# A change to a kernel

A Trainium2 kernel in raw Bass. Each change is traced through the code before it is run; then its result is given, and at the end why.

## The inputs

From the reference program:

~~~python
kernel_name = 'mk_xattn_ffn_d1_seqx_r4_acd5a2'
~~~

The reference program's inputs, by name, type and shape:

~~~text
x: float32 [16, 256, 256]
ctx_1024: float32 [16, 256, 256]
L0_xattn_Wq: float32 [256, 256]
L0_xattn_Wk: float32 [256, 256]
L0_xattn_Wv: float32 [256, 256]
L0_xattn_Wo: float32 [256, 256]
L0_ffn_gate_w: float32 [2, 256]
L0_ffn_w1: float32 [2, 256, 1024]
L0_ffn_b1: float32 [2, 1024]
L0_ffn_w2: float32 [2, 1024, 256]
L0_ffn_b2: float32 [2, 256]
L0_ffn_sw1: float32 [256, 1024]
L0_ffn_sb1: float32 [1024]
L0_ffn_sw2: float32 [1024, 256]
L0_ffn_sb2: float32 [256]
~~~

## The kernel

This version passes the check below.

~~~python
from contextlib import ExitStack
import concourse.bass as bass
from concourse import mybir
ALU = mybir.AluOpType
ACT = mybir.ActivationFunctionType
AX_X = mybir.AxisListType.X
F32 = mybir.dt.float32
F32R = mybir.dt.float32r
BF16 = mybir.dt.bfloat16
P = 128
BATCH, SEQ, D = 16, 256, 256
HEADS, HD = 16, 16
PAIRS = HEADS // 2
BLOCK = 64
NBLK = SEQ // BLOCK
HIDDEN = 1024
EXPERTS = 3
DC = D // P
TT = SEQ // P
HT = HIDDEN // P
UNITS = EXPERTS * HT // 2
PAIR_UP = {0: 6, 3: 7, 6: 8}
PAIR_DOWN = {1: 5, 4: 6, 7: 7}
SCORE_STEPS = ((0,), (1, 2, 3), (4, 5, 6), (7, 8), (9, 10, 11), (12, 13), (14, 15))
EARLY_PIECES = 4
EPS = 1e-5
QSCALE = HD ** -0.5
SHIFT_ROW = 96
SROWS = 16
S_JOBS = [("s", j) for j in range(PAIRS * TT)]
ST_JOBS = [("st", j) for j in range(HEADS)]
NEXT_JOBS = [("xT", 0), ("k", 0), ("q", 0), ("v", 0)]
CYCLE = (S_JOBS + [("mT", 0)] + NEXT_JOBS[:3] + ST_JOBS
         + [("at", 0), ("wo", 0), ("x2T", 0), NEXT_JOBS[3], ("mk", 0)])
WORK_BANKS = 3
PROJ_ORDER = (1, 0, 2, 3)
STAGES, LATE_STAGES = 7, 3
SLOTS = [n % STAGES for n in range(2 * STAGES)] + [n % LATE_STAGES for n in range(10)]
BANK = {job: n % WORK_BANKS for n, job in enumerate(CYCLE)}
BANK["mk", 0] = WORK_BANKS - 1
EVACUATED = {"s": ("max_done", PAIRS * TT), "st": ("exp_done", HEADS), "mT": ("m_lo", 1), "at": ("at_lo", 1),
             "wo": ("x1_done", 1), "xT": ("xT_lo", 1), "q": ("q_lo", 1), "k": ("k_lo", 1), "v": ("v_copied", 1),
             "x2T": ("x2_lo", 1), "mk": ("mask_copied", 1)}
SEMS = (
    "ident_loaded indicator_loaded consts_loaded proj_loaded0 proj_loaded1 proj_loaded2 proj_loaded3 "
    "stage_loaded0 stage_loaded1 stage_loaded2 stage_loaded3 stage_loaded4 stage_loaded5 stage_loaded6 x_loaded res_loaded ctx_loaded first_q_bounced first_k_bounced q_bounced k_bounced q_spread k_spread "
    "m_bounced shift_spread out_done "
    "xT_full q_full k_full v_full s_full mT_full st_full pv_done o_full at_full wo_full x2T_full mk_full "
    "hid_full w2_done "
    "proj_hi xT_hi q_hi k_hi c_hi v_copied mT_hi exp_done at_hi x2_hi mask_copied relu_done stage_hi "
    "bias_summed consts_made ln1_step ln2_step gate_step ln1_done xT_lo q_lo k_lo max_done m_lo inverted t_done at_lo x1_done ln2_done "
    "diag_done x2_lo y_done proj_lo stage_lo_dve "
    "zeroed stage_lo_pool x2_step x2_masked veps1_done veps2_done rstd1_done rstd2_done c_lo hl_done x1b_done"
).split()
def R(ap):
    return ap.bitcast(F32R)
def xattn_ffn(nc, x, ctxT, wT, w1, w2, b1, b2, gate_w, ident, indicator, blocksum, headsum, out):
    with ExitStack() as ctx:
        def sb(name, shape, dt=F32):
            return ctx.enter_context(nc.sbuf_tensor(name, shape, dt))
        def ps(name, shape):
            return ctx.enter_context(nc.psum_tensor(name, shape, F32))
        sem = {name: ctx.enter_context(nc.semaphore(name)) for name in SEMS}
        wp_hi, wp_lo = sb("wp_hi", [P, 4, DC, D]), sb("wp_lo", [P, 4, DC, D])
        w1_hi, w1_lo = sb("w1_hi", [P, EXPERTS, DC, HIDDEN]), sb("w1_lo", [P, EXPERTS, DC, HIDDEN])
        w2_hi, w2_lo = sb("w2_hi", [P, EXPERTS * HT, D]), sb("w2_lo", [P, EXPERTS * HT, D])
        id32, id16, ones16 = sb("id32", [P, P]), sb("id16", [P, P], BF16), sb("ones16", [P, P], BF16)
        bias1 = sb("bias1", [P, EXPERTS * HT])
        bias2 = sb("bias2", [P, D])
        gate = sb("gate", [P, 2, D])
        bsum, hsum = sb("bsum", [P, 32]), sb("hsum", [P, NBLK, 32])
        xin, x1, x1b = (sb(n, [P, TT, D]) for n in ("xin", "x1", "x1b"))
        xhat = sb("xhat", [P, TT, D])
        ctx_in = sb("ctx_in", [P, DC, SEQ])
        c_hi, c_lo = sb("c_hi_t", [P, DC, SEQ]), sb("c_lo_t", [P, DC, SEQ])
        a_hi, a_lo = sb("a_hi_t", [P, DC, SEQ]), sb("a_lo_t", [P, DC, SEQ])
        T = sb("T", [P, PAIRS, SEQ])
        qn = T[:, 0:4, :].rearrange("p (part c) t -> p part c t", part=2)
        kn = T[:, 4:8, :].rearrange("p (part c) t -> p part c t", part=2)
        QP, KP = sb("QP", [P, PAIRS, SEQ]), sb("KP", [P, PAIRS, 2, SEQ])
        V = sb("V", [P, TT, HEADS, 32])
        PT = sb("PT", [P, 4, TT, SEQ])
        nmax = sb("nmax", [P, TT, HEADS * NBLK])
        mT = sb("mT", [P, 2, P])
        X2 = sb("X2", [P, EXPERTS, 2, DC, SEQ])
        maskT = sb("maskT", [P, SEQ])
        diag = sb("diag", [P, TT, P], BF16)
        h32, hh, hl = (sb(n, [P, 2, 2, SEQ]) for n in ("h32", "hh", "hl"))
        stats, mv, rstd = sb("stats", [P, 2, TT, 6]), sb("mv", [P, 2, TT, 2]), sb("rstd", [P, 2, TT])
        veps, eps, power = sb("veps", [P, 2, TT]), sb("eps", [P, TT]), sb("power", [P, TT])
        pause = sb("pause", [1, 1])
        gsc, mask = sb("gsc", [P, 2, TT]), sb("mask", [P, TT])
        work = ps("work", [P, WORK_BANKS, 512])
        nd = ps("nd", [P, 2, 2, SEQ])
        hid, acc = ps("hid", [P, 2, 2, SEQ]), ps("acc", [P, TT, D])
        scratch_q = nc.dram_tensor("scratch_q", [2, D, SEQ], F32, kind="Internal").ap()
        scratch_k = nc.dram_tensor("scratch_k", [2, D, SEQ], F32, kind="Internal").ap()
        scratch_m = nc.dram_tensor("scratch_m", [2, HEADS * NBLK, SEQ], F32, kind="Internal").ap()
        def w1_piece(w, n):
            e, c, half = n // 4, n // 2 % 2, n % 2
            return w[:, e, c, 512 * half:512 * half + 512]
        def w2_piece(w, n):
            return w[:, 2 * n:2 * n + 2, :]
        pieces = [(w1_piece(w1, n), w1_piece(w1_hi, n), w1_piece(w1_lo, n)) for n in range(12)]
        pieces += [(w2_piece(w2, n), w2_piece(w2_hi, n), w2_piece(w2_lo, n)) for n in range(12)]
        def stage(n, like):
            s = (h32[:, 0], h32[:, 1], x1b[:, :, :], *(PT[:, k] for k in range(4)))[SLOTS[n]]
            s = s.rearrange("p a t -> p (a t)")
            return s.rearrange("p (a b) -> p a b", a=2) if len(like.shape) == 3 else s
        def loaded(n):
            return sem[f"stage_loaded{SLOTS[n]}"], 16 * SLOTS[:n + 1].count(SLOTS[n])
        def by_vector(n):
            return n % 2 == 1 and n < 2 * STAGES
        def low_done(n):
            return (sem["stage_lo_dve" if by_vector(n) else "stage_lo_pool"],
                    sum(by_vector(m) == by_vector(n) for m in range(n + 1)))
        def unit_pieces(u):
            n = EARLY_PIECES + 2 * (u - 1)
            return range(n, min(n + 2, len(pieces))) if u else ()
        block = ctx.enter_context(nc.Block())
        @block.sync
        def _(sp):
            def load_x(n, first=False):
                if not first:
                    sp.wait_ge(sem["ln1_done"], n)
                sp.dma_start(xin[:, :, :], x[n].rearrange("(t p) d -> p t d", p=P)).then_inc(sem["x_loaded"], 16)
            def load_residual(n, first=False):
                if not first:
                    sp.wait_ge(sem["x1b_done"], n)
                sp.dma_start(x1[:, :, :], x[n].rearrange("(t p) d -> p t d", p=P)).then_inc(sem["res_loaded"], 16)
            def load_ctx(n, first=False):
                if not first:
                    sp.wait_ge(sem["c_lo"], n)
                sp.dma_start(ctx_in[:, :, :], ctxT[n].rearrange("(c p) t -> p c t", p=P)) \
                    .then_inc(sem["ctx_loaded"], 16)
            def bounce(n, part_done, parts, scratch, done):
                sp.wait_ge(sem[part_done], n + 1)
                sp.dma_start(scratch.rearrange("h (c p) t -> p h c t", p=P), parts).then_inc(sem[done], 16)
            def spread(bounced, q_bounced, k_bounced):
                sp.wait_ge(sem[k_bounced], bounced)
                for slot, part in enumerate((0, 0, 1)):
                    src = scratch_k[part].rearrange("(p s d) t -> s d p t", s=2, d=HD)
                    for s in range(2):
                        r = 48 * s + 16 * slot
                        sp.dma_start(KP[r:r + HD, :, s, :], src[s]).then_inc(sem["k_spread"], 16)
                sp.wait_ge(sem[q_bounced], bounced)
                for slot, part in enumerate((0, 1, 0)):
                    src = scratch_q[part].rearrange("(p s d) t -> s d p t", s=2, d=HD)
                    for s in range(2):
                        r = 48 * s + 16 * slot
                        sp.dma_start(QP[r:r + HD, :, :], src[s]).then_inc(sem["q_spread"], 16)
            def bounces(n):
                bounce(n, "k_lo", kn, scratch_k, "k_bounced")
                bounce(n, "q_lo", qn, scratch_q, "q_bounced")
            def shift(n):
                sp.wait_ge(sem["m_lo"], n + 1)
                rows = HEADS * NBLK
                for t in range(TT):
                    sp.dma_start(scratch_m[:, :, P * t:P * t + P].rearrange("h r q -> r h q"),
                                 mT[rows * t:rows * t + rows, :, :]).then_inc(sem["m_bounced"], 16)
                sp.wait_ge(sem["m_bounced"], 32 * n + 32)
                for part in range(2):
                    r = SHIFT_ROW + 8 * part
                    sp.dma_start(QP[r:r + 8, :, :], scratch_m[part].rearrange("(p r) t -> r p t", r=8)) \
                        .then_inc(sem["shift_spread"], 16)
            def store(n):
                sp.wait_ge(sem["y_done"], n + 1)
                sp.dma_start(out[n].rearrange("(t p) d -> p t d", p=P), x1b[:, :, :]).then_inc(sem["out_done"], 16)
            def iteration(i, ffn, more, last_load=False):
                shift(i)
                if more:
                    bounces(i + 1)
                if ffn:
                    load_residual(i)
                if more:
                    assert HEADS == 16
                    sp.wait_ge(sem["st_full"], 16 * (i + 1))
                    spread(16 * (i + 1), "q_bounced", "k_bounced")
                if more and not last_load:
                    load_ctx(i + 2)
                    load_x(i + 2)
                if ffn:
                    store(i - 1)
            def load_projection(n):
                w = PROJ_ORDER[n]
                sp.dma_start(PT[:, w], wT[w]).then_inc(sem[f"proj_loaded{n}"], 16)
            load_x(0, first=True)
            load_projection(0)
            load_ctx(0, first=True)
            sp.dma_start(id32[:, :], ident).then_inc(sem["ident_loaded"], 16)
            load_projection(1)
            load_projection(2)
            load_projection(3)
            sp.dma_start(x1[SHIFT_ROW:SHIFT_ROW + SROWS, :, :], indicator).then_inc(sem["indicator_loaded"], 16)
            for dst, src in ((bias1[:, :], b1), (bsum[:, :], blocksum), (hsum[:, :, :], headsum),
                             (gate[:, :, :], bass.AP(tensor=gate_w.tensor, offset=0, ap=[[0, P], [D, 2], [1, D]])),
                             (maskT[:, :], bass.AP(tensor=b2.tensor, offset=0, ap=[[0, P], [1, D]])),
                             (mT[:, :, :].rearrange("p a b -> p (a b)"), bass.AP(tensor=b2.tensor, offset=D, ap=[[0, P], [1, D]])),
                             (bias2[:, :], bass.AP(tensor=b2.tensor, offset=2 * D, ap=[[0, P], [1, D]]))):
                sp.dma_start(dst, src).then_inc(sem["consts_loaded"], 16)
            bounce(0, "k_lo", kn, scratch_k, "first_k_bounced")
            bounce(0, "q_lo", qn, scratch_q, "first_q_bounced")
            sp.wait_ge(sem["zeroed"], 6)
            spread(16, "first_q_bounced", "first_k_bounced")
            sp.wait_ge(sem["consts_made"], 1)
            load_residual(0, first=True)
            load_ctx(1)
            load_x(1)
            iteration(0, False, True)
            with sp.Fori(1, BATCH - 2) as i:
                iteration(i, True, True)
            iteration(BATCH - 2, True, True, last_load=True)
            iteration(BATCH - 1, True, False)
            store(BATCH - 1)
            sp.wait_ge(sem["out_done"], 16 * BATCH)
        @block.tensor
        def _(pe):
            def claim(i, job, more=True):
                same = [j for j in CYCLE if BANK[j] == BANK[job] and (more or j not in NEXT_JOBS)]
                at = same.index(job)
                before, iteration = (same[at - 1], i) if at else (same[-1], i - 1)
                name, count = EVACUATED[before[0]]
                n = iteration + 1 if before in NEXT_JOBS else iteration
                value = n * count + before[1] + 1
                if type(value) is not int or value > 0:
                    pe.wait_ge(sem[name], value)
                return work[:, BANK[job], :]
            def split_product(dst, stat, mov, first=True, last=True):
                steps = [(s, m) for c in range(len(stat)) for s, m in
                         ((stat[c][0], mov[c][0]), (stat[c][0], mov[c][1]), (stat[c][1], mov[c][0]))]
                for n, (s, m) in enumerate(steps):
                    mm = nc.tensor.matmul(dst, R(s), R(m), start=first and n == 0, stop=last and n == len(steps) - 1)
                return mm
            def front_xT(n, bank=None):
                bank = claim(n - 1, ("xT", 0)) if bank is None else bank
                pe.wait_ge(sem["ln1_done"], n + 1)
                for c in range(DC):
                    for t in range(TT):
                        mm = nc.tensor.transpose(bank[:, SEQ * c + P * t:SEQ * c + P * t + P],
                                                 xhat[:, t, P * c:P * c + P], id32[:, :])
                mm.then_inc(sem["xT_full"], 1)
            def front_project(n, name, w, src_hi, src_lo, ready, bank=None):
                bank = claim(n - 1, (name, 0)) if bank is None else bank
                pe.wait_ge(sem[ready], n + 1)
                for o in range(DC):
                    cols = slice(P * o, P * o + P)
                    mm = split_product(bank[:, SEQ * o:SEQ * o + SEQ],
                                       [(wp_hi[:, w, c, cols], wp_lo[:, w, c, cols]) for c in range(DC)],
                                       [(src_hi[:, c, :], src_lo[:, c, :]) for c in range(DC)])
                mm.then_inc(sem[f"{name}_full"], 1)
            def front_v(n, bank=None):
                bank = claim(n - 1, ("v", 0)) if bank is None else bank
                for t in range(TT):
                    rows = slice(P * t, P * t + P)
                    mm = split_product(bank[:, D * t:D * t + D],
                                       [(c_hi[:, c, rows], c_lo[:, c, rows]) for c in range(DC)],
                                       [(wp_hi[:, 2, c, :], wp_lo[:, 2, c, :]) for c in range(DC)])
                mm.then_inc(sem["v_full"], 1)
            def scores(i, j):
                bank = claim(i, ("s", j))
                if j == 0:
                    pe.wait_ge(sem["q_spread"], 96 * i + 96)
                    pe.wait_ge(sem["k_spread"], 96 * i + 96)
                t, p = j // PAIRS, j % PAIRS
                nc.tensor.matmul(bank, R(QP[0:SHIFT_ROW, p, P * t:P * t + P]), R(KP[0:SHIFT_ROW, p, :, :]),
                                 start=True, stop=True).then_inc(sem["s_full"], 1)
            def maxima(i):
                bank = claim(i, ("mT", 0))
                pe.wait_ge(sem["max_done"], PAIRS * TT * (i + 1))
                nc.tensor.transpose(bank[:, 0:P], nmax[:, :, :].rearrange("q t r -> q (t r)"), id32[:, :]) \
                    .then_inc(sem["mT_full"], 1)
            def scores_t(i, j, more):
                bank = claim(i, ("st", j), more)
                if j == 0:
                    pe.wait_ge(sem["shift_spread"], 32 * i + 32)
                p, s = j // 2, j % 2
                for t in range(TT):
                    mm = nc.tensor.matmul(bank[:, SEQ * t:SEQ * t + SEQ], R(KP[:, p, s, P * t:P * t + P]),
                                          R(QP[:, p, :]), start=True, stop=True)
                mm.then_inc(sem["st_full"], 1)
            def values(i, p):
                if p == 0:
                    pe.wait_ge(sem["v_copied"], i + 1)
                if p >= 2:
                    pe.wait_ge(sem["t_done"], PAIRS * i + p - 1)
                pe.wait_ge(sem["exp_done"], HEADS * i + 2 * p + 2)
                for kind in range(2):
                    for s in range(2):
                        for t in range(TT):
                            r = 32 * (2 * s + t)
                            mm = nc.tensor.matmul(nd[r:r + 32, p % 2, kind, :],
                                                  V[:, t, 2 * p + s, :] if kind == 0 else bsum[:, :],
                                                  PT[:, (2 * p + s) % 4, t, :], start=True, stop=True)
                mm.then_inc(sem["pv_done"], 1)
            def attention_out(i, more):
                bank = claim(i, ("at", 0), more).rearrange("p (c t) -> p c t", c=DC)
                pe.wait_ge(sem["t_done"], PAIRS * (i + 1))
                pairs = T[:, :, :].rearrange("p (c q) t -> p q c t", c=DC)
                for r in range(NBLK):
                    queries = slice(BLOCK * r, BLOCK * r + BLOCK)
                    for q in range(4):
                        mm = nc.tensor.matmul(bank[32 * q:32 * q + 32, :, queries], hsum[:, r, :],
                                              pairs[:, q, :, queries], start=True, stop=True)
                mm.then_inc(sem["at_full"], 1)
            def project_out(i, more):
                bank = claim(i, ("wo", 0), more)
                pe.wait_ge(sem["at_lo"], i + 1)
                for t in range(TT):
                    rows = slice(P * t, P * t + P)
                    mm = split_product(bank[:, D * t:D * t + D],
                                       [(a_hi[:, c, rows], a_lo[:, c, rows]) for c in range(DC)],
                                       [(wp_hi[:, 3, c, :], wp_lo[:, 3, c, :]) for c in range(DC)])
                mm.then_inc(sem["wo_full"], 1)
            def prep_tokens(i, more):
                bank = claim(i, ("x2T", 0), more)
                pe.wait_ge(sem["ln2_done"], i + 1)
                for c in range(DC):
                    for t in range(TT):
                        mm = nc.tensor.transpose(bank[:, SEQ * c + P * t:SEQ * c + P * t + P],
                                                 xhat[:, t, P * c:P * c + P], id32[:, :])
                mm.then_inc(sem["x2T_full"], 1)
            def prep_mask(i, more):
                bank = claim(i, ("mk", 0), more)
                pe.wait_ge(sem["diag_done"], i + 1)
                nc.tensor.matmul(bank[:, 0:SEQ], ones16[:, :], diag[:, :, :], start=True, stop=True) \
                    .then_inc(sem["mk_full"], 1)
            def ffn_up(n, u):
                if u == 0:
                    pe.wait_ge(sem["x2_lo"], n + 1)
                if u == HT // 2:
                    pe.wait_ge(sem["x2_masked"], n + 1)
                if u >= 2:
                    pe.wait_ge(sem["relu_done"], 2 * (UNITS * n + u - 1))
                for a in range(2):
                    e, t = (2 * u + a) // HT, (2 * u + a) % HT
                    cols = slice(P * t, P * t + P)
                    mm = split_product(hid[:, u % 2, a, :],
                                       [(w1_hi[:, e, c, cols], w1_lo[:, e, c, cols]) for c in range(DC)],
                                       [(X2[:, e, 0, c, :], X2[:, e, 1, c, :]) for c in range(DC)])
                mm.then_inc(sem["hid_full"], 1)
            def ffn_down(n, u):
                pe.wait_ge(sem["hl_done"], UNITS * n + u + 1)
                if u == 0 and type(n) is int and n > 0:
                    pe.wait_ge(sem["y_done"], n)
                for a in range(2):
                    for t in range(TT):
                        rows = slice(P * t, P * t + P)
                        for k, (h, w) in enumerate(((hh, w2_hi), (hh, w2_lo), (hl, w2_hi))):
                            mm = nc.tensor.matmul(acc[:, t, :], R(h[:, u % 2, a, rows]), R(w[:, 2 * u + a, :]),
                                                  start=(u == 0 and a == 0 and t == 0 and k == 0),
                                                  stop=(u == UNITS - 1 and a == 1 and k == 2),
                                                  skip_group_check=True)
                mm.then_inc(sem["w2_done"], 1)
            def iteration(i, ffn, more):
                def up(u):
                    if ffn:
                        ffn_up(i - 1, u)
                def down(u):
                    if ffn:
                        ffn_down(i - 1, u)
                for step, jobs in enumerate(SCORE_STEPS):
                    for j in jobs:
                        scores(i, j)
                    if step % 2 == 0:
                        up(step // 2 + 1)
                    else:
                        down(step // 2)
                maxima(i)
                down(3)
                if more:
                    front_xT(i + 1)
                up(5)
                if more:
                    front_project(i + 1, "k", 1, c_hi, c_lo, "c_lo")
                    front_project(i + 1, "q", 0, a_hi, a_lo, "xT_lo")
                down(4)
                if not more:
                    up(6)
                    down(5)
                scores_t(i, 0, more)
                scores_t(i, 1, more)
                for p in range(PAIRS):
                    if p in PAIR_UP and (more or p > 0):
                        up(PAIR_UP[p])
                    if p in PAIR_DOWN and (more or p > 1):
                        down(PAIR_DOWN[p])
                    if p + 1 < PAIRS:
                        scores_t(i, 2 * p + 2, more)
                        scores_t(i, 2 * p + 3, more)
                    values(i, p)
                up(9)
                down(8)
                attention_out(i, more)
                up(10)
                project_out(i, more)
                down(9)
                up(11)
                down(10)
                prep_tokens(i, more)
                if more:
                    front_v(i + 1)
                down(11)
                if not ffn:
                    pe.wait_ge(*low_done(2 * STAGES - 1))
                    pe.wait_ge(*low_done(len(pieces) - 1))
                ffn_up(i, 0)
                prep_mask(i, more)
            pe.wait_ge(sem["ident_loaded"], 16)
            front_xT(0, work[:, 2, :])
            pe.wait_ge(sem["proj_lo"], 1)
            front_project(0, "k", 1, c_hi, c_lo, "c_lo", nd[:, 1].rearrange("p a b -> p (a b)"))
            pe.wait_ge(sem["proj_lo"], 2)
            front_project(0, "q", 0, a_hi, a_lo, "xT_lo", nd[:, 0].rearrange("p a b -> p (a b)"))
            pe.wait_ge(sem["proj_lo"], 3)
            front_v(0, acc.rearrange("p a b -> p (a b)"))
            pe.wait_ge(sem["consts_made"], 1)
            for name in ("xT_lo", "q_lo", "k_lo", "v_copied"):
                pe.wait_ge(sem[name], 1)
            iteration(0, False, True)
            with pe.Fori(1, BATCH - 1) as i:
                iteration(i, True, True)
            iteration(BATCH - 1, True, False)
            for u in range(1, UNITS):
                ffn_up(BATCH - 1, u)
                ffn_down(BATCH - 1, u - 1)
            ffn_down(BATCH - 1, UNITS - 1)
        @block.scalar
        def _(act):
            def high(i, full, src, dst, done, scale=1.0):
                act.wait_ge(sem[full], i + 1)
                nc.scalar.activation(R(dst), src, ACT.Copy, scale=scale).then_inc(sem[done], 1)
            def work_bank(name, shape="p (c t) -> p c t"):
                return work[:, BANK[(name, 0)], :].rearrange(shape, c=2)
            def two(tensor):
                return tensor[:, :, :]
            def front_x(n, src_x=None):
                high(n, "xT_full", work_bank("xT") if src_x is None else src_x, two(a_hi), "xT_hi")
            def front_qk(n, src_q=None, src_k=None):
                high(n, "k_full", work_bank("k") if src_k is None else src_k, kn[:, 0], "k_hi")
                high(n, "q_full", work_bank("q") if src_q is None else src_q, qn[:, 0], "q_hi", QSCALE)
            def front_v(n, src_v=None):
                src_v = work_bank("v") if src_v is None else src_v
                act.wait_ge(sem["v_full"], n + 1)
                for b in range(2):
                    rows = slice(BLOCK * b, BLOCK * b + BLOCK)
                    last = nc.scalar.activation(V[rows, :, :, HD * b:HD * b + HD],
                                                src_v[rows].rearrange("p t (h d) -> p t h d", h=HEADS), ACT.Copy)
                last.then_inc(sem["v_copied"], 1)
            def context_high(n):
                act.wait_ge(sem["ctx_loaded"], 16 * n + 16)
                if type(n) is not int or n > 0:
                    act.wait_ge(sem["v_full"], n)
                nc.scalar.activation(R(c_hi[:, :, :]), ctx_in[:, :, :], ACT.Copy).then_inc(sem["c_hi"], 1)
            def split_high(n):
                act.wait_ge(*loaded(n))
                nc.scalar.activation(R(pieces[n][1]), stage(n, pieces[n][1]), ACT.Copy).then_inc(sem["stage_hi"], 1)
            def exps(i, j):
                act.wait_ge(sem["st_full"], HEADS * i + j + 1)
                if j % 2 == 0:
                    act.wait_ge(sem["pv_done"], PAIRS * i + max(j // 2 - 1, 0))
                nc.scalar.activation(PT[:, j % 4].rearrange("p t q -> p (t q)"), work[:, BANK[("st", j)], :],
                                     ACT.Exp).then_inc(sem["exp_done"], 1)
            def relu(n, u):
                act.wait_ge(sem["hid_full"], UNITS * n + u + 1)
                if u >= 2:
                    act.wait_ge(sem["hl_done"], UNITS * n + u - 1)
                    act.wait_ge(sem["w2_done"], UNITS * n + u - 1)
                for a in range(2):
                    k = 2 * u + a
                    for dst in (h32[:, u % 2, a, :], R(hh[:, u % 2, a, :])):
                        last = nc.scalar.activation(dst, hid[:, u % 2, a, :], ACT.Relu, bias=bias1[:, k:k + 1])
                    last.then_inc(sem["relu_done"], 1)
            def unit(i, u, ffn):
                if ffn:
                    relu(i - 1, u)
                else:
                    for n in unit_pieces(u):
                        split_high(n)
            def iteration(i, ffn, more):
                if more:
                    context_high(i + 1)
                for u in range(1, 4):
                    unit(i, u, ffn)
                high(i, "mT_full", work[:, BANK[("mT", 0)], 0:P], mT[:, 0, :], "mT_hi")
                unit(i, 4, ffn)
                if more:
                    front_x(i + 1)
                unit(i, 5, ffn)
                if more:
                    front_qk(i + 1)
                if not ffn:
                    act.wait_ge(*low_done(2 * STAGES - 1))
                    act.wait_ge(*low_done(2 * STAGES - 2))
                exps(i, 0)
                exps(i, 1)
                for p in range(PAIRS):
                    if p in PAIR_UP:
                        unit(i, PAIR_UP[p], ffn)
                    if p + 1 < PAIRS:
                        exps(i, 2 * p + 2)
                        exps(i, 2 * p + 3)
                unit(i, 9, ffn)
                high(i, "at_full", work_bank("at"), two(a_hi), "at_hi")
                unit(i, 10, ffn)
                unit(i, 11, ffn)
                act.wait_ge(sem["x2T_full"], i + 1)
                nc.scalar.activation(R(X2[:, 0, 0]), work_bank("x2T"), ACT.Copy).then_inc(sem["x2_hi"], 1)
                if more:
                    front_v(i + 1)
                relu(i, 0)
                act.wait_ge(sem["mk_full"], i + 1)
                nc.scalar.activation(maskT[:, :], work[:, BANK[("mk", 0)], 0:SEQ], ACT.Copy) \
                    .then_inc(sem["mask_copied"], 1)
            def projection_high(n):
                w = PROJ_ORDER[n]
                act.wait_ge(sem[f"proj_loaded{n}"], 16)
                nc.scalar.activation(R(wp_hi[:, w]), PT[:, w], ACT.Copy).then_inc(sem["proj_hi"], 1)
            projection_high(0)
            context_high(0)
            projection_high(1)
            front_x(0, work[:, 2, :].rearrange("p (c t) -> p c t", c=2))
            front_qk(0, nd[:, 0], nd[:, 1])
            projection_high(2)
            projection_high(3)
            act.wait_ge(sem["zeroed"], 6)
            front_v(0, acc[:, :, :])
            for n in range(EARLY_PIECES):
                split_high(n)
            iteration(0, False, True)
            with act.Fori(1, BATCH - 1) as i:
                iteration(i, True, True)
            iteration(BATCH - 1, True, False)
            for u in range(1, UNITS):
                relu(BATCH - 1, u)
        @block.vector
        def _(dve):
            def low(i, hi_done, src, hi, dst, done, scale=1.0):
                dve.wait_ge(sem[hi_done], i + 1)
                nc.vector.scalar_tensor_tensor(out=R(dst), in0=src, scalar=scale, in1=hi, op0=ALU.mult,
                                               op1=ALU.subtract).then_inc(sem[done], 1)
            def work_bank(name):
                return work[:, BANK[(name, 0)], :].rearrange("p (c t) -> p c t", c=2)
            def norm_stats(i, src, which):
                step = f"ln{which + 1}_step"
                for t in range(TT):
                    last = nc.vector.bn_stats(stats[:, which, t, :], src[:, t, :])
                last.then_inc(sem[step], 1)
                dve.wait_ge(sem[step], 2 * i + 1)
                nc.vector.memset(pause[0:1, :], 0.0)
                for t in range(TT):
                    last = nc.vector.bn_aggr(mv[:, which, t, :], stats[:, which, t, :])
                last.then_inc(sem[step], 1)
            def norm_apply(i, src, which):
                dve.wait_ge(sem[f"rstd{which + 1}_done"], i + 1)
                for t in range(TT):
                    last = nc.vector.tensor_scalar(xhat[:, t, :], src[:, t, :], mv[:, which, t, 0:1],
                                                   rstd[:, which, t:t + 1], ALU.subtract, ALU.mult)
                last.then_inc(sem[f"ln{which + 1}_done"], 1)
            def norm1_stats(n):
                dve.wait_ge(sem["x_loaded"], 16 * n + 16)
                norm_stats(n, xin, 0)
            def norm1_apply(n, first=False):
                if type(n) is not int or n > 1:
                    dve.wait_ge(sem["x2T_full"], n - 1)
                norm_apply(n, xin, 0)
            def front_xT(n, src=None):
                low(n, "xT_hi", work_bank("xT") if src is None else src, a_hi[:, :, :], a_lo[:, :, :], "xT_lo")
            def front_qk(n, src_q=None, src_k=None):
                low(n, "k_hi", work_bank("k") if src_k is None else src_k, kn[:, 0], kn[:, 1], "k_lo")
                low(n, "q_hi", work_bank("q") if src_q is None else src_q, qn[:, 0], qn[:, 1], "q_lo", QSCALE)
            def maximum(i, j):
                dve.wait_ge(sem["s_full"], PAIRS * TT * i + j + 1)
                t, p = j // PAIRS, j % PAIRS
                nc.vector.tensor_reduce(nmax[:, t, 8 * p:8 * p + 8],
                                        work[:, BANK[("s", j)], :].rearrange("q (b k) -> q b k", k=BLOCK),
                                        AX_X, ALU.max, negate=True).then_inc(sem["max_done"], 1)
            def divide(i, p):
                dve.wait_ge(sem["pv_done"], PAIRS * i + p + 1)
                nc.vector.reciprocal(T[:, p, :], nd[:, p % 2, 1, :]).then_inc(sem["inverted"], 1)
                dve.wait_ge(sem["inverted"], PAIRS * i + p + 1)
                nc.vector.tensor_tensor(T[:, p, :], nd[:, p % 2, 0, :], T[:, p, :], ALU.mult) \
                    .then_inc(sem["t_done"], 1)
            def residual(i):
                dve.wait_ge(sem["wo_full"], i + 1)
                dve.wait_ge(sem["res_loaded"], 16 * i + 16)
                nc.vector.tensor_tensor(x1[:, :, :], work_bank("wo"), x1[:, :, :], ALU.add) \
                    .then_inc(sem["x1_done"], 1)
            def norm2_stats(i):
                dve.wait_ge(sem["x1_done"], i + 1)
                norm_stats(i, x1, 1)
            def norm2_apply(i, more):
                if more:
                    dve.wait_ge(sem["xT_full"], i + 2)
                norm_apply(i, x1, 1)
            def gate_scores(i):
                dve.wait_ge(sem["ln2_done"], i + 1)
                for e in range(2):
                    for t in range(TT):
                        last = nc.vector.tensor_tensor_reduce(
                            out=PT[:, e, t, :], in0=xhat[:, t, :], in1=gate[:, e, :], scale=1.0, scalar=0.0,
                            op0=ALU.mult, op1=ALU.add, accum_out=gsc[:, e, t:t + 1])
                last.then_inc(sem["gate_step"], 1)
            def choose(i):
                dve.wait_ge(sem["gate_step"], 2 * i + 1)
                nc.vector.tensor_tensor(mask[:, :], gsc[:, 1, :], gsc[:, 0, :], ALU.is_gt) \
                    .then_inc(sem["gate_step"], 1)
                dve.wait_ge(sem["gate_step"], 2 * i + 2)
                for t in range(TT):
                    last = nc.vector.tensor_scalar(diag[:, t, :], id16[:, :], mask[:, t:t + 1], None, ALU.mult)
                last.then_inc(sem["diag_done"], 1)
            def shared_low(i):
                low(i, "x2_hi", work_bank("x2T"), X2[:, 0, 0], X2[:, 0, 1], "x2_lo")
            def finish(n):
                dve.wait_ge(sem["w2_done"], UNITS * n + UNITS)
                dve.wait_ge(sem["x1b_done"], n + 1)
                nc.vector.tensor_tensor(x1b[:, :, :], acc[:, :, :], x1b[:, :, :], ALU.add) \
                    .then_inc(sem["y_done"], 1)
            def split_low(n):
                dve.wait_ge(sem["stage_hi"], n + 1)
                _, hi, lo = pieces[n]
                nc.vector.tensor_tensor(R(lo), stage(n, lo), hi, ALU.subtract).then_inc(sem["stage_lo_dve"], 1)
            def unit(i, u, ffn):
                if not ffn:
                    for n in unit_pieces(u):
                        if by_vector(n):
                            split_low(n)
            def iteration(i, ffn, more):
                for u in range(4):
                    for j in range(4 * u, 4 * u + 4):
                        maximum(i, j)
                    unit(i, u, ffn)
                    if more and u == 1:
                        norm1_stats(i + 1)
                if more:
                    norm1_apply(i + 1)
                low(i, "mT_hi", work[:, BANK[("mT", 0)], 0:P], mT[:, 0, :], mT[:, 1, :], "m_lo")
                if more:
                    front_xT(i + 1)
                unit(i, 4, ffn)
                if more:
                    front_qk(i + 1)
                unit(i, 5, ffn)
                for p in range(PAIRS):
                    if p in PAIR_UP:
                        unit(i, PAIR_UP[p], ffn)
                    if p == 0:
                        dve.wait_ge(sem["q_bounced"], 16 * (i + more))
                        dve.wait_ge(sem["k_bounced"], 16 * (i + more))
                    divide(i, p)
                unit(i, 9, ffn)
                low(i, "at_hi", work_bank("at"), a_hi[:, :, :], a_lo[:, :, :], "at_lo")
                unit(i, 10, ffn)
                unit(i, 11, ffn)
                residual(i)
                norm2_stats(i)
                norm2_apply(i, more)
                gate_scores(i)
                shared_low(i)
                choose(i)
                if ffn:
                    finish(i - 1)
            def projection_low(n):
                w = PROJ_ORDER[n]
                dve.wait_ge(sem["proj_hi"], n + 1)
                nc.vector.tensor_tensor(R(wp_lo[:, w]), PT[:, w], wp_hi[:, w], ALU.subtract) \
                    .then_inc(sem["proj_lo"], 1)
            norm1_stats(0)
            norm1_apply(0)
            projection_low(0)
            projection_low(1)
            front_xT(0, work[:, 2, :].rearrange("p (c t) -> p c t", c=2))
            front_qk(0, nd[:, 0], nd[:, 1])
            projection_low(2)
            projection_low(3)
            dve.wait_ge(sem["indicator_loaded"], 16)
            dve.wait_ge(sem["consts_loaded"], 16 * 7)
            dve.wait_ge(sem["zeroed"], 6)
            rows = slice(SHIFT_ROW, SHIFT_ROW + SROWS)
            for s in range(2):
                nc.vector.tensor_copy(R(KP[rows, :, s, :]), x1[rows, s, None, :].to_broadcast([SROWS, PAIRS, SEQ]))
            nc.vector.tensor_copy(id16[:, :], id32[:, :])
            nc.vector.tensor_tensor(bias2[:, :], bias2[:, :], maskT[:, :], ALU.add).then_inc(sem["bias_summed"], 1)
            dve.wait_ge(sem["bias_summed"], 1)
            nc.vector.tensor_tensor(bias2[:, :], bias2[:, :], mT[:, :, :].rearrange("p a b -> p (a b)"), ALU.add) \
                .then_inc(sem["consts_made"], 1)
            for n in range(EARLY_PIECES):
                if by_vector(n):
                    split_low(n)
            iteration(0, False, True)
            with dve.Fori(1, BATCH - 1) as i:
                iteration(i, True, True)
            iteration(BATCH - 1, True, False)
            finish(BATCH - 1)
        @block.gpsimd
        def _(pool):
            def context_low(n):
                pool.wait_ge(sem["c_hi"], n + 1)
                nc.gpsimd.tensor_tensor(R(c_lo[:, :, :]), ctx_in[:, :, :], c_hi[:, :, :], ALU.subtract) \
                    .then_inc(sem["c_lo"], 1)
            def reciprocal_deviation(i, which):
                pool.wait_ge(sem[f"ln{which + 1}_step"], 2 * i + 2)
                nc.gpsimd.tensor_tensor(veps[:, which, :], mv[:, which, :, 1], eps[:, :], ALU.add) \
                    .then_inc(sem[f"veps{which + 1}_done"], 1)
                pool.wait_ge(sem[f"veps{which + 1}_done"], i + 1)
                nc.gpsimd.tensor_tensor(rstd[:, which, :], veps[:, which, :], power[:, :], ALU.pow) \
                    .then_inc(sem[f"rstd{which + 1}_done"], 1)
            def hidden_low(n, u):
                for a in range(2):
                    pool.wait_ge(sem["relu_done"], 2 * (UNITS * n + u) + a + 1)
                    last = nc.gpsimd.tensor_tensor(R(hl[:, u % 2, a]), h32[:, u % 2, a], hh[:, u % 2, a],
                                                   ALU.subtract)
                last.then_inc(sem["hl_done"], 1)
            shared, first, second = (X2[:, e].rearrange("p h c t -> p (h c) t") for e in range(EXPERTS))
            def second_input(i):
                pool.wait_ge(sem["x2_lo"], i + 1)
                pool.wait_ge(sem["mask_copied"], i + 1)
                nc.gpsimd.tensor_tensor(R(second), shared, maskT[:, None, :].to_broadcast([P, 2 * DC, SEQ]),
                                        ALU.mult).then_inc(sem["x2_step"], 1)
            def first_input(i):
                pool.wait_ge(sem["x2_step"], i + 1)
                nc.gpsimd.tensor_tensor(R(first), shared, second, ALU.subtract).then_inc(sem["x2_masked"], 1)
            def add_bias(i):
                pool.wait_ge(sem["x1_done"], i + 1)
                pool.wait_ge(sem["ln2_done"], i + 1)
                pool.wait_ge(sem["out_done"], 16 * i)
                nc.gpsimd.tensor_tensor(x1b[:, :, :], x1[:, :, :], bias2[:, None, :].to_broadcast([P, TT, D]),
                                        ALU.add).then_inc(sem["x1b_done"], 1)
            def load(n):
                if SLOTS[n] in SLOTS[:n]:
                    last = max(m for m in range(n) if SLOTS[m] == SLOTS[n])
                    pool.wait_ge(*low_done(last))
                elif SLOTS[n] >= 3:
                    pool.wait_ge(sem["proj_lo"], 4)
                pool.dma_start(stage(n, pieces[n][0]), pieces[n][0]).then_inc(loaded(n)[0], 16)
            def split_low(n):
                pool.wait_ge(sem["stage_hi"], n + 1)
                _, hi, lo = pieces[n]
                nc.gpsimd.tensor_tensor(R(lo), stage(n, lo), hi, ALU.subtract).then_inc(sem["stage_lo_pool"], 1)
            def split_and_load(n):
                if not by_vector(n):
                    split_low(n)
                if SLOTS[n] in SLOTS[n + 1:]:
                    load(SLOTS.index(SLOTS[n], n + 1))
            def beside(n, u):
                if u == 0:
                    second_input(n)
                if u == 1:
                    first_input(n)
                if u == 3:
                    add_bias(n)
            def iteration(i, ffn, more):
                for u in range(UNITS):
                    if ffn and u == UNITS - 1:
                        reciprocal_deviation(i, 1)
                    if ffn:
                        hidden_low(i - 1, u)
                        beside(i - 1, u)
                    else:
                        for n in unit_pieces(u):
                            split_and_load(n)
                    if more and u == 2:
                        reciprocal_deviation(i + 1, 0)
                        context_low(i + 1)
                if not ffn:
                    reciprocal_deviation(i, 1)
            nc.gpsimd.memset(power[:, :], -0.5).then_inc(sem["zeroed"], 1)
            nc.gpsimd.memset(eps[:, :], EPS).then_inc(sem["zeroed"], 1)
            nc.gpsimd.memset(KP[:, :, :, :], 0.0).then_inc(sem["zeroed"], 1)
            pool.wait_ge(sem["zeroed"], 3)
            reciprocal_deviation(0, 0)
            context_low(0)
            for n in range(LATE_STAGES):
                load(n)
            nc.gpsimd.memset(QP[:, :, :], 0.0).then_inc(sem["zeroed"], 1)
            nc.gpsimd.memset(V[:, :, :, :], 0.0).then_inc(sem["zeroed"], 1)
            nc.gpsimd.memset(ones16[:, :], 1.0).then_inc(sem["zeroed"], 1)
            for n in range(LATE_STAGES, STAGES):
                load(n)
            for n in range(EARLY_PIECES):
                split_and_load(n)
            iteration(0, False, True)
            with pool.Fori(1, BATCH - 1) as i:
                iteration(i, True, True)
            iteration(BATCH - 1, True, False)
            for u in range(UNITS):
                hidden_low(BATCH - 1, u)
                beside(BATCH - 1, u)
def kernel(**inputs):
    import numpy as np
    import concourse.bacc as bacc
    from concourse.bass_utils import run_bass_kernel_spmd
    def lay(a):
        return np.ascontiguousarray(a)
    def cols(w):
        w = np.asarray(w)
        return w.reshape(-1, P, w.shape[-1]).transpose(1, 0, 2)
    pattern_blocks, band = 8, 3
    seen = np.zeros((NBLK, NBLK), np.float32)
    for r in range(NBLK):
        for c in range(pattern_blocks):
            if abs(r - c) <= band:
                seen[r, min(c, NBLK - 1)] += 1
    part = np.arange(P)
    blocksum = (part[:, None] // BLOCK == np.arange(32)[None] // HD).astype(np.float32)
    same = ((part[:, None] // 64 == np.arange(32)[None] // HD)
            & (part[:, None] % HD == np.arange(32)[None] % HD))
    headsum = seen.T[part // HD % NBLK][:, :, None] * same[:, None, :]
    indicator = np.zeros((2, 2, NBLK, 2, SEQ), np.float32)
    for s in range(2):
        for b in range(NBLK):
            indicator[:, s, b, s, BLOCK * b:BLOCK * b + BLOCK] = 1.0
    w1 = [inputs["L0_ffn_sw1"], inputs["L0_ffn_w1"][0], inputs["L0_ffn_w1"][1]]
    w2 = [inputs["L0_ffn_sw2"], inputs["L0_ffn_w2"][0], inputs["L0_ffn_w2"][1]]
    b1 = [inputs["L0_ffn_sb1"], inputs["L0_ffn_b1"][0], inputs["L0_ffn_b1"][1]]
    b2 = [inputs["L0_ffn_sb2"], inputs["L0_ffn_b2"][0], inputs["L0_ffn_b2"][1]]
    arrays = {
        "x": lay(inputs["x"]),
        "ctxT": lay(np.asarray(inputs["ctx_1024"]).transpose(0, 2, 1)),
        "wT": lay(np.stack([cols(np.asarray(inputs[f"L0_xattn_W{n}"]).T) for n in "qkvo"])),
        "w1": lay(np.stack([cols(w) for w in w1], axis=1)),
        "w2": lay(np.concatenate([cols(w) for w in w2], axis=1)),
        "b1": lay(np.concatenate([np.asarray(b).reshape(-1, P).T for b in b1], axis=1)),
        "b2": lay(np.stack([np.asarray(b) for b in b2])),
        "gate_w": lay(inputs["L0_ffn_gate_w"]),
        "ident": np.eye(P, dtype=np.float32),
        "indicator": lay(indicator.reshape(SROWS, 2, SEQ)),
        "blocksum": lay(blocksum),
        "headsum": lay(headsum),
    }
    nc = bacc.Bacc("TRN2", target_bir_lowering=False, num_devices=1)
    args = [nc.dram_tensor(name, a.shape, F32, kind="ExternalInput").ap() for name, a in arrays.items()]
    out = nc.dram_tensor("out", (BATCH, SEQ, D), F32, kind="ExternalOutput").ap()
    xattn_ffn(nc, *args, out)
    r = run_bass_kernel_spmd(nc, [arrays], core_ids=[0])
    return r.results[0]["out"]
~~~

## The check

Each version is built for the chip and then run in the instruction-level simulator with its race detector on. The run must end, and the outputs must be finite and agree with the reference within bounds. A version can fail by a data race, a semaphore race, a deadlock, NaN or inf, wrong values, a read of memory that it has not written, or a refusal by the build. The simulator fills memory that was never written with NaN and refuses most reads of bytes that still belong to an earlier tile.

## Change 1, to the kernel above

~~~diff
--- before.py
+++ after.py
@@ -21,7 +21,7 @@
 UNITS = EXPERTS * HT // 2
 PAIR_UP = {0: 6, 3: 7, 6: 8}
 PAIR_DOWN = {1: 5, 4: 6, 7: 7}
-SCORE_STEPS = ((0,), (1, 2, 3), (4, 5, 6), (7, 8), (9, 10, 11), (12, 13), (14, 15))
+SCORE_STEPS = ((0,), (1, 2), (3, 4, 5), (6, 7), (8, 9, 10), (11, 12), (13, 14, 15))
 EARLY_PIECES = 4
 EPS = 1e-5
 QSCALE = HD ** -0.5
~~~

### Trace

1. The diff has one hunk, the constant `SCORE_STEPS`. It regroups the score jobs as (0), (1,2), (3,4,5), (6,7), (8,9,10), (11,12), (13,14,15). Only the tensor engine's `iteration` uses it. Touched: the position of `scores` (work banks 0-2, `s_full`) relative to `up` (`hid`, `hid_full`) and `down` (`acc`, `w2_done`). No shape or semaphore changes.

2. Is every job still issued once and in order? 1+2+3+2+3+2+3 = 16, ascending. There are still seven steps, so up1, down0, up2, down1, up3, down2, up4 keep their order. `claim` follows `CYCLE`, which is unchanged, so the work-bank claims match the issue order. This closes.

3. Which jobs moved? Job 3 now follows down0 (it preceded it); 6 follows up2; 8 follows down1; 11 follows up3; 13 follows down2. Every moved score is later, so any up/down after it lost whatever wait its `claim` supplied.

4. Could later scores deadlock? The Pool's `reciprocal_deviation(i + 1, 0)` needs `norm1_stats`, behind maxima 0-7, hence score 7. It stands after `hidden_low` of unit 2. On the tensor queue before score 7 stand up1, down0 and up2. down0 needs `hl_done` for unit 0, produced earlier on the Pool; up2 needs both relus of unit 0. down1 needs unit 1 and down2 needs unit 2, both ahead of that Pool wait. down3 comes after `maxima`. No cycle.

5. What orders down0's first write of `acc` after the previous reader? `finish(n)` reads it: `nc.vector.tensor_tensor(x1b[:, :, :], acc[:, :, :], ...).then_inc(sem["y_done"], 1)`. On the vector queue `finish(i - 1)` is the last instruction of iteration i. The guard in `ffn_down` is `if u == 0 and type(n) is int and n > 0: pe.wait_ge(sem["y_done"], n)`. Inside `Fori(1, BATCH - 1)` n is a loop value, so that wait is not emitted.

6. Before the change: score 3 sits on bank 0 (3 % 3) after score 0, so its claim waits `max_done` >= 16i + 1. `maximum(i, 0)` follows the previous iteration's `finish` on the vector queue, which the Trainium skill's PSUM page calls strict FIFO. Score 3 stood before down0, so that wait ordered `acc` implicitly.

7. After the change only scores 0, 1, 2 precede down0. Bank 0's last job in `CYCLE` is `v` (index 39): score 0 waits `v_copied`. Bank 1's last is `wo` (37, since `mk` is moved to bank 2): score 1 waits `x1_done` >= i. Bank 2's last is `mk`: score 2 waits `mask_copied` >= i. That last one implies `choose(i - 1)`, through `diag_done` and `mk_full`, but `finish(i - 2)` comes after `choose(i - 1)`.

8. Do other waits before down0 cover it? `q_spread` and `k_spread` come from the sync queue, where `spread` precedes `store`, the waiter on `y_done`. `hl_done` >= 12n + 1 needs `hidden_low(n, 0)`, behind `relu(n, 0)`; the Pool's last vector-derived wait before it is `ln2_step`, ahead of `finish`. The Pool's earlier `add_bias(i - 2)` waits `out_done` of 16(i - 2), which covers stores up to i - 3. up1 has no wait. None reaches `y_done` for i - 2.

9. Trips. i = 1: n = 0, no earlier `finish`; clean. i = 2: down0 of n = 1 writes `acc[:, 0, :]` with `start=True`, while `finish(0)` at the end of vector iteration 1 may still be reading `acc`. Middle trip i = 8: `finish(6)` against down0 of n = 7, likewise. Last, i = 15: n = 14 is an int, so `y_done` >= 14 is waited; clean. The skill adds that a TensorE write and a VectorE read on one bank and quadrant at once raise a collision.

10. The other moved scores: score 6's claim was ahead of up2, but `hid` reuse has its own `relu_done` wait; down1 onwards accumulate after down0. Waiters on `hid_full` and `w2_done` do not touch the score operands. These close.

11. Weighing: counts, claims and progress hold. The fault is the lost order between `finish(i - 2)` reading `acc` and down0 of i - 1 overwriting it, for loop trips from i = 2. The missing edge exists on every schedule, whether or not times overlap, so the forecast is a data race reported by the detector, ahead of any wrong values.

Verdict before the run: it fails with a data race (chance of passing: 5 in 100).

### Result

The version failed with a data race.

~~~text
PsumBankConflict: PSUM bank conflict (core 0): PE WRITE(acc) and the earlier DVE READ(acc) both use PSUM bank 7, partitions 0-31, and nothing orders them: the earlier instruction is DVE instruction #155 and engine PE is only synchronized with DVE instructions through #154.
Prior Instruction I-2982 : DVE TensorTensor wait:S[x1b_done]>=R[DVE_DVE___fori_2786_i_snap_2789] out=[dt.float32@x1b_set:[[512, 128], [1, 512]]] in=[dt.float32@acc_set:[[512, 128], [1, 512]], dt.float32@x1b_set:[[512, 128], [1, 512]]] op=AluOpType.add  update:S[y_done]++1
Current Instruction I-585 :  PE Matmult wait:S[hl_done]>=R[PE_tmp_582] out=[dt.float32@acc_set:[[512, 128], [1, 256]]] in=[dt.float32r@w2_hi_set:[[6144, 128], [1, 256]], dt.float32r@hh_set:[[1024, 128], [1, 128]]] start_tensor_calc=True stop_tensor_calc=False tile_size=(128, 128) tile_position=(0, 0) 
~~~

## Trying a fix

Steps 5 to 9 found this fault. PE I-585 is down0's `start_tensor_calc=True` matmul into `acc`; DVE I-2982, instruction #155, is `finish`, and PE knows DVE only through #154. The guard in `ffn_down` must also emit its `y_done` wait for a loop value.

~~~diff
--- before.py
+++ after.py
@@ -341,5 +341,5 @@
             def ffn_down(n, u):
                 pe.wait_ge(sem["hl_done"], UNITS * n + u + 1)
-                if u == 0 and type(n) is int and n > 0:
+                if u == 0 and (type(n) is not int or n > 0):
                     pe.wait_ge(sem["y_done"], n)
                 for a in range(2):
~~~

In the loop, down0 of n = i - 1 now waits `y_done` >= i - 1, which counts `finish(i - 2)`. At i = 1 the value is 0 and passes. All tensor work that `finish(i - 2)` needs, directly or through the Pool's `x1b_done`, is issued by the end of iteration i - 1, so no cycle appears, and `finish(i - 1)` follows this down0's `w2_done`, so its increment cannot race. The remaining risk is a second lost edge, but the other moved jobs keep explicit waits. Chance of passing: 94 in 100.

The patched version passed the check.

The run confirms that the emitted `y_done` wait orders down0 behind `finish(i - 2)` and that no deadlock or second lost edge shows in this check; the patched version was not run on a chip. The patch cures the fault and keeps the whole regrouping. It gives up only the overlap of down0 with `finish(i - 2)`, which was unsafe. The same wait could stand in the tensor `iteration`, before `down(0)`.

## Why change 1 failed

A matmul that restarts `acc` must be ordered after the vector read of its previous sums, here by a wait that counts that read or a later compute instruction of the vector queue, directly or through other engines' waits. Before the change score 3 supplied this order by accident: its claim of bank 0 waited for a maximum that follows `finish(i - 2)` in vector program order.

A chip could be harmed: the Trainium skill's PSUM page says TensorE writing and VectorE reading one bank and quadrant together raises a collision with wrong data, and the early write can also replace sums not yet read. Whether the times overlap there is not run.

The trace in hindsight. Steps 5 to 9 decided it, and the message confirmed the `acc` pair that step 11 forecast. The counts of steps 2 and 7 hold: 16 jobs, with `wo` before score 1 and `v` before score 0. Step 10 holds: up2 and up3, the only up units that a moved score crossed, have their own `relu_done` wait, and up1, which `if u >= 2` leaves without one, keeps its place after score 0. Step 3's "any up/down after it" is too wide: only the one unit that each moved score crossed lost that score's wait, since the later units still follow the score. The failing run stopped at the conflict, so it did not test the finding of step 4 that no deadlock arises. The patched version keeps the regrouping and ran to the end, which agrees with the waits that step 4 lists.

To carry over. When matmuls are reordered against work that claims banks, check which wait of the moved job also ordered another buffer's reuse, above all where the explicit wait is emitted only for integer indices and not inside the hardware loop.
